# A change to a kernel

A Trainium2 kernel in raw Bass for eight cores. Each change is traced through the code before it is run; then its result is given, and at the end why.

## The inputs

From the reference program:

~~~python
kernel_name = 'mk_seq_postln_d1_jaxref_4096_555321'
def setup_inputs(seed: int = 0):
    np.random.seed(seed)
    _w = jnp.asarray
    def _L0_attn_setup():
        import jax, jax.numpy as jnp
        import numpy as np
        BLOCK_H = 32
        BLOCK_W = 32
        N_FEAT = 4096
        K_FEAT = 4096
        key = jax.random.key(seed)
        k1, k2, k3 = jax.random.split(key, 3)
        data = jax.random.normal(k1, (4, 1024, K_FEAT), dtype=jnp.float32)
        weight = jax.random.normal(k2, (N_FEAT, K_FEAT), dtype=jnp.float32) * 0.02
        nb, kb = (N_FEAT // BLOCK_H, K_FEAT // BLOCK_W)
        block_pattern = jax.random.randint(k3, (nb, kb), 0, 2, dtype=jnp.int32)
        mask = jnp.repeat(jnp.repeat(block_pattern, BLOCK_H, axis=0), BLOCK_W, axis=1)
        return {'data': data, 'weight': weight, 'mask': mask}
    _L0_attn_in = _L0_attn_setup()
    def _L0_ffn_setup():
        import jax, jax.numpy as jnp
        import numpy as np
        OUT, IN = (4096, 4096)
        PACKED = (OUT * IN + 1) // 2
        def _dequant_weight(weight_packed, scale, zero_point):
            low = (weight_packed & 15).astype(jnp.float32)
            high = (weight_packed >> 4 & 15).astype(jnp.float32)
            unpacked = jnp.stack([low, high], axis=1).reshape(-1)
            w = unpacked[:OUT * IN].reshape(OUT, IN)
            return (w - zero_point) * scale
        key = jax.random.key(seed)
        k1, k2, k3, k4, k5 = jax.random.split(key, 5)
        x = jax.random.normal(k1, (4, 2048, IN), dtype=jnp.float32)
        weight_packed = jax.random.randint(k2, (PACKED,), 0, 256, dtype=jnp.int32)
        scale = jax.random.uniform(k3, (OUT, 1), dtype=jnp.float32) * 0.01 + 0.0001
        zero_point = jax.random.uniform(k4, (OUT, 1), dtype=jnp.float32) * 8.0
        bias = jax.random.normal(k5, (OUT,), dtype=jnp.float32) * 0.02
        return {'x': x, 'weight_packed': weight_packed, 'scale': scale, 'zero_point': zero_point, 'bias': bias}
    _L0_ffn_in = _L0_ffn_setup()
    _d = {
        "L0_attn_data": _L0_attn_in["data"],
        "L0_attn_weight": _L0_attn_in["weight"],
        "L0_attn_mask": _L0_attn_in["mask"],
        "L0_ffn_weight_packed": _L0_ffn_in["weight_packed"],
        "L0_ffn_scale": _L0_ffn_in["scale"],
        "L0_ffn_zero_point": _L0_ffn_in["zero_point"],
        "L0_ffn_bias": _L0_ffn_in["bias"],
    }
    _x0 = _d["L0_attn_data"]
    _d["L0_attn_data"] = jax.random.normal(jax.random.fold_in(jax.random.key(seed), 1), (2, 4096, 4096), dtype=_x0.dtype)
    del _x0
    return _d
~~~

## The kernel

This version passes the check below. Parts that the changes do not touch are left out, as marked.

~~~python
import numpy as np
from contextlib import ExitStack
import concourse.bass as bass
import concourse.mybir as mybir
from concourse.bass_utils import run_bass_kernel_spmd
F32 = mybir.dt.float32
BF16 = mybir.dt.bfloat16
I32 = mybir.dt.int32
AF = mybir.ActivationFunctionType
ALU = mybir.AluOpType
AX = mybir.AxisListType
N_CORES = 8
KAPPA = 0.5 ** 0.5
def build_program(D, SC):
    assert D == 4096 and SC == 1024
    C = 32
    HW = 512
    NV0 = 1
    NCG = 8
    NCH = 8
    nc = bass.Bass("TRN2", target_bir_lowering=False,
                   dynamic_dma_scratch_size=1024)
    t_xk = nc.dram_tensor("xk", [NCG, 128, 4 * SC], F32, kind="ExternalInput")
    t_w0 = nc.dram_tensor("w0", [NCG, 128, 512 * NV0], F32, kind="ExternalInput")
    t_w2 = nc.dram_tensor("w2", [8, 128, 1024], F32, kind="ExternalInput")
    t_w1 = nc.dram_tensor("w1", [C - NV0 - 2, 2, 128, 2048], F32, kind="ExternalInput")
    t_mk = nc.dram_tensor("mk", [C, 2, 128, 2048], I32, kind="ExternalInput")
    t_pk = nc.dram_tensor("pk", [NCH, 8, 64, 2048], I32, kind="ExternalInput")
    t_szb = nc.dram_tensor("szb", [NCH, 3 * HW], F32, kind="ExternalInput")
    t_sh = nc.dram_tensor("sh", [128, 1], I32, kind="ExternalInput")
    t_out = nc.dram_tensor("out", [SC, D], F32, kind="ExternalOutput")
    with ExitStack() as st_:
        E = st_.enter_context
        xbuf = E(nc.sbuf_tensor("xbuf", [128, 2 * C * HW], BF16))
        hbuf = E(nc.sbuf_tensor("hbuf", [128, 2 * C * HW], BF16))
        ring = E(nc.sbuf_tensor("ring", [128, 20480], F32))
        acc = E(nc.sbuf_tensor("acc", [128, 3072], F32))
        ones = E(nc.sbuf_tensor("ones", [128, 128], F32))
        invd = E(nc.sbuf_tensor("invd", [128, 1], F32))
        one1 = E(nc.sbuf_tensor("one1", [128, 1], F32))
        epsk = E(nc.sbuf_tensor("epsk", [128, 1], F32))
        bmr = E(nc.sbuf_tensor("bmr", [128, 2 * 2 * C], F32))
        bm = E(nc.sbuf_tensor("bm", [128, 4 * C], F32))
        shs = E(nc.sbuf_tensor("shs", [128, 1], I32))
        epsc = E(nc.sbuf_tensor("epsc", [128, 1], F32))
        mv1 = E(nc.sbuf_tensor("mv1", [128, 16], F32))
        nv1 = E(nc.sbuf_tensor("nv1", [128, 8], F32))
        rr1 = E(nc.sbuf_tensor("rr1", [128, 8], F32))
        esum = E(nc.sbuf_tensor("esum", [128, 8], F32))
        st2 = E(nc.sbuf_tensor("st2", [128, 128], F32))
        red2 = E(nc.sbuf_tensor("red2", [128, 16], F32))
        mv2 = E(nc.sbuf_tensor("mv2", [128, 16], F32))
        nv2 = E(nc.sbuf_tensor("nv2", [128, 8], F32))
        rr2 = E(nc.sbuf_tensor("rr2", [128, 8], F32))
        nm2 = E(nc.sbuf_tensor("nm2", [128, 8], F32))
        ring_bf = ring.bitcast(BF16)
        ring_i = ring.bitcast(I32)
        hst = hbuf.bitcast(F32)
# ... lines 59 to 61 left out
        ps = [E(nc.psum_tensor("ps%d" % i, [128, HW], F32)) for i in range(8)]
        RB_WM, RB_WR, RB_MR = 0, 32768, 57344
        def f32_at(byte, n):
            return ring[:, byte // 4: byte // 4 + n]
        def i32_at(byte, n):
            return ring_i[:, byte // 4: byte // 4 + n]
        def bf_at(byte, n):
            return ring_bf[:, byte // 2: byte // 2 + n]
        def wm_w(v, c):
            o = 4096 * (v % 4) + 128 * c
            return ring_bf[:, o: o + 128]
        def xt(h, c):
            o = C * HW * h + HW * c
            return xbuf[:, o: o + HW]
        def ht(h, v):
            o = C * HW * h + HW * v
            return hbuf[:, o: o + HW]
        def slab(v):
            return bf_at(RB_WR + 1024 * v, HW) if v < 24 else bf_at(1024 * (v - 24), HW)
        def slab4(k):
            return bf_at(RB_WR + 4096 * k, 4 * HW) if k < 6 else bf_at(4096 * (k - 6), 4 * HW)
        def hct(j, n):
            o = 2 * D * (j // 2) + 2 * HW * n + j % 2
            return bass.AP(xbuf, o, [[2 * C * HW, 128], [2, HW]])
        def x2_cols(j, c0, cn):
            o = 2 * D * (j // 2) + 2 * c0 + j % 2
            return bass.AP(xbuf, o, [[2 * C * HW, 128], [2, cn]])
        def h_tok(h, v, j):
            o = C * HW * h + HW * v + 256 * (j // 2) + j % 2
            return bass.AP(hbuf, o, [[2 * C * HW, 128], [2, 128]])
        def acc_tok(o, j):
            return bass.AP(acc, o + 256 * (j // 2) + j % 2, [[3072, 128], [2, 128]])
        def stg_at(k):
            return 24576 // 4 + 1024 * (k % 2)
        def tmp(t):
            return f32_at(8192 + 2048 * t, HW)
        def fout(j, half):
            b = RB_MR if j % 2 == 0 else 16384
            return f32_at(b + 8192 * half, 2048)
        def out_cols(j, c0, cn):
            return bass.AP(t_out, D * (256 * (j // 2) + j % 2) + c0, [[2 * D, 128], [1, cn]])
        def bcrow(n, r):
            o = 1536 * (n % 2) + HW * r
            return acc[:, o: o + HW]
        def acc_s(h):
            return acc[:, HW * h: HW * (h + 1)]
        def acc_q(h):
            return acc[:, SC + HW * h: SC + HW * (h + 1)]
        def acc_e(h):
            o = 2 * D * h + 3584
            return x_f[:, o: o + HW]
        def acc_e_tok(h, j):
            o = 2 * D * h + 3584 + 256 * (j // 2) + j % 2
            return bass.AP(x_f, o, [[C * HW, 128], [2, 128]])
        def sqb(i):
            return acc[:, 2 * SC + HW * (i % 2): 2 * SC + HW * (i % 2 + 1)]
        def ures(n, j):
            return f32_at(16384 + 2048 * (j % 4), HW) if n < NCH - 1 else tmp(2 + j % 2)
        def tslot(n, j):
            return j % 4 if n < NCH - 1 else j % 2
        def junk(t):
            return bf_at(8192 + 2048 * t, HW)
        def idx(v, h):
            if v < C - 4:
                return 2 * v + h
            return 2 * (C - 4) + 4 * h + (v - (C - 4))
        vh = sorted(((v, h) for v in range(C) for h in range(2)), key=lambda a: idx(*a))
        NWC = NCG + 8 + 2 * (C - NV0 - 2)
        def wchunk(v, j):
            return NCG + 4 * (v - NV0) + j if v < NV0 + 2 else NCG + 8 + 2 * (v - NV0 - 2) + j
        ACT_MASKS = (8, 9)
        def nred(i):
            return i + 1 - sum(1 for k in ACT_MASKS if k <= i)
        def w0_at(g):
            return RB_WR + 2048 * (g % 4)
        def w2_at(j):
            return RB_WR + (8192 + 4096 * j) % 24576
        def wslot(v, j):
            return (2 * (v - NV0 - 2) + j + 2) % 3
        def wturn(v, j):
            return (2 * (v - NV0 - 2) + j) // 3
        def bank1(v, h):
            return (2 * v + h) % 8
        BANK2 = (2, 4, 6, 1, 5, 7, 0, 3)
        def sem(name):
            return E(nc.semaphore(name))
# ... lines 148 to 157 left out
        q_out = [sem("q_out%d" % i) for i in range(4)]
        s_cst = sem("s_constants")
        s_az = sem("s_acc_zeroed")
        s_red = sem("s_mask_reduced")
# ... lines 162 to 166 left out
        s_g1 = sem("s_gemm1")
        s_ev = sem("s_h_evicted")
        s_sq = sem("s_h_squared")
        s_as = sem("s_acc_sum")
        s_aq = sem("s_acc_squares")
        s_mb = sem("s_mean_bcast")
        s_st = sem("s_stats_columns")
        s_sc = sem("s_stats_scaled")
        s_nv = sem("s_negvar1")
        s_ln = sem("s_logvar1")
        s_r = sem("s_rstd1")
        s_cen = sem("s_h_centered")
        s_ea = sem("s_acc_centered")
        s_em = sem("s_centered_cols")
        s_es = sem("s_centered_sum")
# ... lines 182 to 184 left out
        s_cast = sem("s_slab_cast")
        s_slab = sem("s_slab_free")
        s_g2 = sem("s_gemm2")
        s_a, s_b, s_c, s_x2 = sem("s_epi_scaled"), sem("s_epi_zero"), sem("s_epi_res"), sem("s_epi_x2")
        s_q2 = sem("s_squares2")
        s_red2, s_mv2, s_nv2 = sem("s_sums2"), sem("s_means2"), sem("s_negvar2")
        s_ln2, s_r2, s_nm2 = sem("s_logvar2"), sem("s_rstd2"), sem("s_shift2")
        s_fa, s_fv = sem("s_final_scalar"), sem("s_final_vector")
        blk = E(nc.Block())
        @blk.sync
        def _(e):
            def load_mask(i):
                if i - 3 in ACT_MASKS:
                    e.wait_ge(s_ra, 2 * (i - 3 - ACT_MASKS[0]) + 2)
                elif i >= 3:
                    e.wait_ge(s_red, nred(i - 3))
                e.dma_start(out=i32_at(RB_MR + 8192 * (i % 3), 2048),
                            in_=t_mk.ap()[i // 2, i % 2]).then_inc(q_m[i % 3], 16)
            def load_x(g):
                if g >= 4:
                    e.wait_ge(s_xc, g - 3)
                if g < NCG - 1:
                    e.dma_start(out=hst[:, 4096 * (g % 4): 4096 * (g % 4 + 1)],
                                in_=t_xk.ap()[g]).then_inc(q_x[g % 4], 16)
                else:
                    for k in range(4):
                        o = 4096 * (g % 4) + 1024 * k
                        e.dma_start(out=hst[:, o: o + 1024],
                                    in_=t_xk.ap()[g][:, 1024 * k: 1024 * (k + 1)]
                                    ).then_inc(q_xl[k], 16)
            def load_w0(g):
                if g >= 4:
                    e.wait_ge(s_wf, g - 3)
                e.dma_start(out=f32_at(w0_at(g), 512), in_=t_w0.ap()[g]).then_inc(q_w0[g % 4], 16)
            def load_w_quarter(j):
                if j >= 4:
                    e.wait_ge(s_wf, (NCG, NCG, NCG + 1, NCG + 2)[j - 4])
                e.dma_start(out=f32_at(w2_at(j), 1024), in_=t_w2.ap()[j]).then_inc(q_w2[j], 16)
            def load_w(v, j):
                i = 2 * (v - NV0 - 2) + j
                s = wslot(v, j)
                e.wait_ge(s_wf, (NCG + 4, NCG + 6, NCG + 8)[i] if i < 3 else NCG + 8 + i - 2)
                e.dma_start(out=f32_at(RB_WR + 8192 * s, 2048),
                            in_=t_w1.ap()[v - NV0 - 2, j]).then_inc(q_w[s], 16)
            def load_rows(n):
                if n < 2:
                    e.wait_ge(s_st, 2)
                    e.wait_ge(s_mb, 2)
                    e.wait_ge(s_aq, 2 * C)
                else:
                    e.wait_ge(s_x2, 8 * (n - 1))
                e.dma_start(out=acc[:, 1536 * (n % 2): 1536 * (n % 2 + 1)],
                            in_=bass.AP(t_szb, 1536 * n, [[0, 128], [1, 1536]])
                            ).then_inc(q_bc[n % 2], 16)
# ... lines 239 to 283 left out
            for j in range(7):
                for half in range(2):
                    e.wait_ge(s_fv if half == 0 else s_fa, j + 1)
                    e.dma_start(out=out_cols(j, 2048 * half, 2048),
                                in_=fout(j, half)).then_inc(q_out[2 * (j % 2) + half], 16)
# ... lines 289 to 292 left out
            for i in range(4):
                e.wait_ge(q_out[i], 64 if i < 2 else 80)
        @blk.gpsimd
        def _(e):
            e.memset(acc[:, 0: 2 * SC], 0.0).then_inc(s_az, 1)
            e.wait_ge(s_az, 1)
            def add_stats(i):
                v, h = vh[i]
                e.wait_ge(s_ev, i + 1)
                if v > 0:
                    e.wait_ge(s_as, idx(v - 1, h) + 1)
                e.tensor_tensor(acc_s(h), acc_s(h), ht(h, v), ALU.add).then_inc(s_as, 1)
                e.wait_ge(s_sq, i + 1)
                if v > 0:
                    e.wait_ge(s_aq, idx(v - 1, h) + 1)
                e.tensor_tensor(acc_q(h), acc_q(h), sqb(i), ALU.add).then_inc(s_aq, 1)
            def add_centered(h, v):
                e.wait_ge(s_cen, C * h + v + 1)
                if v == 1:
                    e.wait_ge(s_g1, 60 + 4 * h)
                    e.tensor_tensor(acc_e(h), ht(h, 0), ht(h, 1), ALU.add).then_inc(s_ea, 1)
                else:
                    e.wait_ge(s_ea, (C - 1) * h + v - 1)
                    e.tensor_tensor(acc_e(h), acc_e(h), ht(h, v), ALU.add).then_inc(s_ea, 1)
            def scale_zero(n):
                e.wait_ge(q_bc[n % 2], 16 * (n // 2 + 1))
                e.tensor_tensor(bcrow(n, 1), bcrow(n, 1), bcrow(n, 0), ALU.mult).then_inc(s_zs, 1)
            for i in range(2 * C - 4):
                add_stats(i)
            cuts = (1, 6, 11, 12, C)
            for t in range(4):
                add_stats(2 * C - 4 + t)
                for v in range(cuts[t], cuts[t + 1]):
                    add_centered(0, v)
            scale_zero(0)
            for v in range(1, C):
                add_centered(1, v)
            for n in range(1, NCH):
                scale_zero(n)
        @blk.vector
        def _(e):
            def reduce_mask(i):
                e.wait_ge(q_m[i % 3], 16 * (i // 3 + 1))
                src = i32_at(RB_MR + 8192 * (i % 3), 2048).rearrange("p (b n) -> p b n", b=2)
                e.tensor_reduce(bmr[:, 2 * i: 2 * i + 2], src, AX.X, ALU.add).then_inc(s_red, 1)
                e.wait_ge(s_red, nred(i))
                e.tensor_scalar(bm[:, 2 * i: 2 * i + 2], bmr[:, 2 * i: 2 * i + 2],
                                0.0, None, ALU.is_gt).then_inc(s_bm, 1)
            def block_mask(i):
                e.wait_ge(s_ra, 2 * (i - ACT_MASKS[0]) + 2)
                e.tensor_scalar(bm[:, 2 * i: 2 * i + 2], bmr[:, 2 * i: 2 * i + 2],
                                0.0, None, ALU.is_gt).then_inc(s_bm, 1)
            def cast_x(g):
                e.wait_ge(q_x[g % 4], 16 * (g // 4 + 1))
                dst = bass.AP(xbuf, 4 * g * HW,
                              [[2 * C * HW, 128], [HW, 4], [C * HW, 2], [1, HW]])
                src = hst[:, 4096 * (g % 4): 4096 * (g % 4 + 1)].rearrange(
                    "p (c h s) -> p c h s", h=2, s=HW)
                e.tensor_copy(dst, src).then_inc(s_xc, 1)
            def cast_x_last(k):
                e.wait_ge(q_xl[k], 16)
                dst = bass.AP(xbuf, (4 * (NCG - 1) + k) * HW,
                              [[2 * C * HW, 128], [C * HW, 2], [1, HW]])
                o = 4096 * ((NCG - 1) % 4) + 1024 * k
                src = hst[:, o: o + 1024].rearrange("p (h s) -> p h s", s=HW)
                e.tensor_copy(dst, src).then_inc(s_xc, 1)
            def regroup_x(h, q):
                e.wait_ge(s_xc, NCG + 3)
                o = C * HW // 2 * h + 64 * q
                pat = [[C * HW, 128], [1, 64], [HW // 2, C]]
                e.transpose(bass.AP(h_i, o, pat), bass.AP(x_i, o, pat)).then_inc(s_rt, 1)
            def evict(i):
                v, h = vh[i]
                e.wait_ge(s_g1, i + 1)
                e.wait_ge(s_rt, 4 * h + 4)
                e.tensor_tensor(ht(h, v), ps[bank1(v, h)][:, 0:HW], ht(h, v),
                                ALU.add).then_inc(s_ev, 1)
            def unpack(n, k):
                i = 8 * n + k
                e.wait_ge(q_pk[i % 3], 16 * (i // 3 + 1))
                t = i32_at(RB_MR + 8192 * (i % 3), 2048)
                e.tensor_scalar(t, t, shs[:, 0:1], 15, ALU.logical_shift_right,
                                ALU.bitwise_and).then_inc(s_un, 1)
            def center(h, v):
                e.wait_ge(s_mb, h + 1)
                m = ps[3 * h][:, 0:HW]
                if v == 0:
                    e.wait_ge(s_as, 60 + 4 * h)
                    e.wait_ge(s_sq, 60 + 4 * h)
                e.scalar_tensor_tensor(ht(h, v), ht(h, v), KAPPA, m, ALU.mult,
                                       ALU.subtract).then_inc(s_cen, 1)
            def turn_h(n, h):
                k = 2 * n + h
                e.wait_ge(s_cen, C * h + 4 * n + 4)
                if k < 2:
                    e.wait_ge(s_g1, 2 * C)
                else:
                    e.wait_ge(q_tr[k - 2], 256)
                e.transpose(bass.AP(ring_i, stg_at(k), [[20480, 128], [32, 4], [128, 8], [1, 32]]),
                            bass.AP(h_i, C * HW // 2 * h + HW // 2 * 4 * n,
                                    [[C * HW, 128], [256, 4], [32, 8], [1, 32]])
                            ).then_inc(s_tp, 1)
            def stats1(h):
                b = ps[2] if h == 0 else ps[5]
                e.wait_ge(s_st, h + 1)
                e.tensor_copy(mv1[:, 8 * h: 8 * h + 8], b[:, 0:8]).then_inc(s_sc, 1)
                e.wait_ge(s_sc, 3 * h + 1)
                e.tensor_tensor(nv1[:, 4 * h: 4 * h + 4], mv1[:, 8 * h: 8 * h + 4],
                                mv1[:, 8 * h: 8 * h + 4], ALU.mult).then_inc(s_sc, 1)
                e.wait_ge(s_sc, 3 * h + 2)
                e.tensor_tensor(nv1[:, 4 * h: 4 * h + 4], nv1[:, 4 * h: 4 * h + 4],
                                mv1[:, 8 * h + 4: 8 * h + 8], ALU.subtract).then_inc(s_sc, 1)
            def centered_sum(h):
                e.wait_ge(s_em, h + 1)
                b = ps[BANK2[4 * h]]
                e.tensor_copy(esum[:, 4 * h: 4 * h + 4], b[:, 0:4]).then_inc(s_es, 1)
            def epi_scale(n, j):
                i = 8 * n + j
                e.wait_ge(s_g2, i + 1)
                e.wait_ge(q_bc[n % 2], 16 * (n // 2 + 1))
                e.wait_ge(s_r, j // 4 + 1)
                if n == NCH - 1:
                    e.wait_ge(s_q2, 8 * n if j < 2 else i - 1)
                elif i >= 4:
                    e.wait_ge(s_q2, i - 3)
                e.scalar_tensor_tensor(tmp(tslot(n, j)), ps[BANK2[j]][:, 0:HW], rr1[:, j: j + 1],
                                       bcrow(n, 0), ALU.mult, ALU.mult).then_inc(s_a, 1)
            def epi_zero(n, j):
                i = 8 * n + j
                if n == NCH - 1 and j < 2:
                    e.wait_ge(s_q2, 8 * n)
                elif n == NCH - 1:
                    e.wait_ge(s_x2, i - 1)
                elif i >= 4:
                    e.wait_ge(s_x2, i - 3)
                e.wait_ge(s_es, j // 4 + 1)
                e.wait_ge(s_zs, n + 1)
                e.wait_ge(q_tr[2 * n + j // 4], 256)
                e.scalar_tensor_tensor(ures(n, j), bcrow(n, 1), esum[:, j: j + 1], hct(j, n),
                                       ALU.mult, ALU.subtract, reverse1=True).then_inc(s_b, 1)
            def epi_res(n, j):
                e.wait_ge(s_b, 8 * n + j + 1)
                e.wait_ge(s_r, j // 4 + 1)
                e.scalar_tensor_tensor(ures(n, j), ures(n, j), rr1[:, j: j + 1], bcrow(n, 2),
                                       ALU.mult, ALU.add).then_inc(s_c, 1)
            def epi_x2(n, j):
                e.wait_ge(s_a, 8 * n + j + 1)
                e.wait_ge(s_c, 8 * n + j + 1)
                e.scalar_tensor_tensor(hct(j, n), tmp(tslot(n, j)), 1.0, ures(n, j),
                                       ALU.mult, ALU.add,
                                       accum_out=st2[:, 16 * j + n: 16 * j + n + 1]
                                       ).then_inc(s_x2, 1)
            def scale_group(n, g):
                for j in range(4 * g, 4 * g + 4):
                    epi_scale(n, j)
            def residual_group(n, g):
                for j in range(4 * g, 4 * g + 4):
                    epi_zero(n, j)
                for j in range(4 * g, 4 * g + 4):
                    epi_res(n, j)
            def x2_group(n, g):
                for j in range(4 * g, 4 * g + 4):
                    epi_x2(n, j)
            def stats2(j):
                e.wait_ge(s_q2, 8 * 7 + j + 1)
                e.wait_ge(s_x2, 8 * 7 + j + 1)
                e.tensor_reduce(red2[:, 2 * j: 2 * j + 2],
                                st2[:, 16 * j: 16 * j + 16].rearrange("p (k n) -> p k n", k=2),
                                AX.X, ALU.add).then_inc(s_red2, 1)
                e.wait_ge(s_red2, j + 1)
                e.tensor_scalar(mv2[:, 2 * j: 2 * j + 2], red2[:, 2 * j: 2 * j + 2],
                                -1.0 / D, None, ALU.mult).then_inc(s_mv2, 1)
                e.wait_ge(s_mv2, j + 1)
                e.scalar_tensor_tensor(nv2[:, j: j + 1], mv2[:, 2 * j: 2 * j + 1],
                                       mv2[:, 2 * j: 2 * j + 1], mv2[:, 2 * j + 1: 2 * j + 2],
                                       ALU.mult, ALU.add).then_inc(s_nv2, 1)
            def finish_cols(j, c0, cn):
                e.wait_ge(s_r2, j + 1)
                if j == 0:
                    e.wait_ge(s_cast, 64)
                if j >= 2:
                    e.wait_ge(q_out[2 * (j % 2)], 16 * (j // 2))
                e.tensor_scalar(fout(j, 0)[:, c0: c0 + cn], x2_cols(j, c0, cn),
                                mv2[:, 2 * j: 2 * j + 1], rr2[:, j: j + 1],
                                ALU.add, ALU.mult).then_inc(s_fv, 1)
            e.memset(ones[:], KAPPA / D).then_inc(s_cst, 1)
            e.memset(invd[:], 1.0 / D).then_inc(s_cst, 1)
            e.memset(one1[:], 1.0).then_inc(s_cst, 1)
            e.memset(epsk[:], 1e-5 * KAPPA * KAPPA).then_inc(s_cst, 1)
            e.memset(epsc[:], 1e-5).then_inc(s_cst, 1)
            for i in range(2 * NV0):
                reduce_mask(i)
            for g in range(NCG):
                if g == NCG - 1:
                    reduce_mask(2)
                    reduce_mask(3)
                    for k in range(4):
                        cast_x_last(k)
                else:
                    cast_x(g)
            regroup_x(0, 0)
# ... lines 494 to 537 left out
            evict(61)
            unpack(0, 6)
            unpack(0, 7)
            for v in range(9, 18):
                center(0, v)
            evict(62)
            stats1(0)
            for v in range(18, 27):
                center(0, v)
            evict(63)
            for v in range(27, C):
                center(0, v)
            for v in range(C):
                if v == 16:
                    stats1(1)
                center(1, v)
            turn_h(0, 0)
            turn_h(0, 1)
            for n in range(NCH - 1):
                if n > 0:
                    scale_group(n - 1, 1)
# ... lines 559 to 580 left out
                unpack(n + 1, 5)
                unpack(n + 1, 6)
                unpack(n + 1, 7)
            n = NCH - 1
            scale_group(n - 1, 1)
            x2_group(n - 1, 1)
            epi_zero(n, 0)
            epi_res(n, 0)
            for j in range(8):
                epi_scale(n, j)
                epi_x2(n, j)
                if j < 7:
                    epi_zero(n, j + 1)
                stats2(j)
                if j < 7:
                    epi_res(n, j + 1)
# ... lines 597 to 600 left out
        def _(e):
            def mask_w0(cg):
                e.wait_ge(q_w0[cg % 4], 16 * (cg // 4 + 1))
                e.wait_ge(s_bm, 2)
                for b in range(4):
                    src = f32_at(w0_at(cg) + 512 * b, 128).rearrange("p (c n) -> p c n", n=32)
                    dst = bass.AP(ring_bf, 512 * cg + 32 * b, [[40960, 128], [128, 4], [1, 32]])
                    i = e.mul(dst, src, bm[:, b: b + 1])
                i.then_inc(s_wf, 1)
            def mask_quarter(j):
                v = 1 + j // 4
                e.wait_ge(s_bm, 2 * v + 2)
                e.wait_ge(q_w2[j], 16)
                for b in range(4):
                    src = f32_at(w2_at(j) + 1024 * b, 256).rearrange("p (c n) -> p c n", n=32)
                    dst = bass.AP(ring_bf, 4096 + 1024 * j + 32 * b, [[40960, 128], [128, 8], [1, 32]])
                    i = e.mul(dst, src, bm[:, 4 * v + b: 4 * v + b + 1])
                i.then_inc(s_wf, 1)
# ... lines 619 to 632 left out
            def sum_mask(i):
                e.wait_ge(q_m[i % 3], 16 * (i // 3 + 1))
                for b in range(2):
                    o = RB_MR + 8192 * (i % 3) + 4096 * b
                    e.activation(f32_at(o, 1024), i32_at(o, 1024), AF.Copy,
                                 accum_out=bmr[:, 2 * i + b: 2 * i + b + 1]).then_inc(s_ra, 1)
            def square(i):
                v, h = vh[i]
                e.wait_ge(s_ev, i + 1)
                if i >= 2:
                    e.wait_ge(s_aq, i - 1)
                e.activation(sqb(i), ht(h, v), AF.Square).then_inc(s_sq, 1)
            def load_packed(i):
                if i < 3:
                    e.wait_ge(s_red, nred(2 * C - 1))
                else:
                    e.wait_ge(s_cast, i - 2)
                e.dma_start(out=i32_at(RB_MR + 8192 * (i % 3), 2048),
                            in_=bass.AP(t_pk, i * 64 * 2048,
                                        [[2048, 64], [0, 2], [1, 2048]])
                            ).then_inc(q_pk[i % 3], 16)
            def cast(n, k):
                i = 8 * n + k
                e.wait_ge(s_un, i + 1)
                if n == 0:
                    e.wait_ge(s_wf, NWC)
                    if k >= 6:
                        e.wait_ge(s_g1, 61)
                elif k < 7:
                    e.wait_ge(s_slab, 7 * (n - 1) + k + 1)
                else:
                    e.wait_ge(s_g2, 8 * n)
                e.copy(slab4(k), i32_at(RB_MR + 8192 * (i % 3), 2048)).then_inc(s_cast, 1)
                if i + 3 < 8 * NCH:
                    load_packed(i + 3)
            def rstd1(h):
                e.wait_ge(s_sc, 3 * h + 3)
                e.activation(nv1[:, 4 * h: 4 * h + 4], nv1[:, 4 * h: 4 * h + 4], AF.Ln,
                             bias=epsk[:], scale=-KAPPA * KAPPA).then_inc(s_ln, 1)
                e.wait_ge(s_ln, h + 1)
                e.activation(rr1[:, 4 * h: 4 * h + 4], nv1[:, 4 * h: 4 * h + 4], AF.Exp,
                             scale=-0.5).then_inc(s_r, 1)
            def square2(n, j):
                e.wait_ge(s_x2, 8 * n + j + 1)
                e.activation(junk(tslot(n, j)), hct(j, n), AF.Square,
                             accum_out=st2[:, 16 * j + 8 + n: 16 * j + 9 + n]).then_inc(s_q2, 1)
            e.wait_ge(s_cst, 5)
            for cg in range(NCG):
                mask_w0(cg)
            for j in range(8):
                mask_quarter(j)
            mask_w(3)
            sum_mask(8)
            sum_mask(9)
            mask_w(4)
            for u in range(C - 5):
                square(2 * u)
                square(2 * u + 1)
                if u + 5 < C:
                    mask_w(u + 5)
            for i in range(3):
                load_packed(i)
            square(54)
            square(55)
            square(56)
            square(57)
            cast(0, 0)
            square(58)
            cast(0, 1)
            cast(0, 2)
            square(59)
            for k in range(3, 6):
                cast(0, k)
            square(60)
            square(61)
            cast(0, 6)
            cast(0, 7)
            square(62)
            rstd1(0)
            square(63)
            rstd1(1)
            for n in range(NCH - 1):
                if n > 0:
                    for t in range(4):
                        square2(n - 1, 4 + t)
                for k in range(5):
# ... lines 719 to 721 left out
                for k in range(5, 8):
                    cast(n + 1, k)
            for t in range(4):
                square2(NCH - 2, 4 + t)
            def rstd2(j):
                e.wait_ge(s_nv2, j + 1)
                e.activation(nv2[:, j: j + 1], nv2[:, j: j + 1], AF.Ln,
                             bias=epsc[:], scale=-1.0).then_inc(s_ln2, 1)
                e.wait_ge(s_ln2, j + 1)
                e.activation(rr2[:, j: j + 1], nv2[:, j: j + 1], AF.Exp,
                             scale=-0.5).then_inc(s_r2, 1)
                e.wait_ge(s_r2, j + 1)
                e.mul(nm2[:, j: j + 1], rr2[:, j: j + 1],
                      mv2[:, 2 * j: 2 * j + 1]).then_inc(s_nm2, 1)
            def finish_half(j, c0, cn):
                e.wait_ge(s_nm2, j + 1)
                if j == 1:
                    e.wait_ge(q_tr[14], 256)
                    e.wait_ge(q_tr[15], 256)
                if j >= 2:
                    e.wait_ge(q_out[2 * (j % 2) + 1], 16 * (j // 2))
                e.activation(fout(j, 1)[:, c0: c0 + cn], x2_cols(j, 2048 + c0, cn), AF.Identity,
                             bias=nm2[:, j: j + 1], scale=rr2[:, j: j + 1]).then_inc(s_fa, 1)
            for j in range(8):
                square2(NCH - 1, j)
# ... lines 747 to 756 left out
        def _(e):
            def g1(v, c, h):
                i = e.matmul(ps[bank1(v, h)][:, 0:HW], wm_w(v, c), xt(h, c),
                             start=(c == 0), stop=(c == C - 1), skip_group_check=True)
                if c == C - 1:
                    i.then_inc(s_g1, 1)
            def run1(v, h):
                if v >= 4:
                    e.wait_ge(s_ev, idx(v - 4, h) + 1)
                for c in range(C):
                    if h == 0:
                        nc_ = 8 if v < NV0 + 2 else 16
                        if c % nc_ == 0:
                            e.wait_ge(s_wf, wchunk(v, c // nc_) + 1)
                    g1(v, c, h)
            def mean_bcast(h):
                e.wait_ge(s_as, 60 + 4 * h)
                e.matmul(ps[3 * h][:, 0:HW], ones[:], acc_s(h), start=True, stop=True,
                         skip_group_check=True).then_inc(s_mb, 1)
            def stat_cols(h):
                b = ps[2] if h == 0 else ps[5]
                e.wait_ge(s_aq, 60 + 4 * h)
                for k in range(2):
                    for j in range(4):
                        i = e.matmul(b[:, 4 * k + j: 4 * k + j + 1],
                                     acc_tok(SC * k + HW * h, j),
                                     invd[:, 0:1], start=True, stop=True,
                                     skip_group_check=True)
                i.then_inc(s_st, 1)
            def sum_cols(h):
                b = ps[BANK2[4 * h]]
                e.wait_ge(s_ea, (C - 1) * (h + 1))
                e.wait_ge(s_a, 4 * h + 1)
                for j in range(4):
                    i = e.matmul(b[:, j: j + 1], acc_e_tok(h, j),
                                 one1[:], start=True, stop=True, skip_group_check=True)
                i.then_inc(s_em, 1)
            def g2(n, j, v):
                h = j // 4
                i = e.matmul(ps[BANK2[j]][:, 0:HW], h_tok(h, v, j % 4), slab(v),
                             start=(v == 0), stop=(v == C - 1), skip_group_check=True)
                if v == C - 1:
                    i.then_inc(s_g2, 1)
                return i
            def keep_busy(n):
                for t in range(n):
                    e.matmul(ps[7][:, 0:HW], wm_w(0, t % 24), xt(t % 2, t % 24),
                             start=True, stop=True, skip_group_check=True)
            e.wait_ge(s_cst, 5)
            for cg in range(NCG):
                if cg == NCG - 1:
                    keep_busy(16)
                e.wait_ge(s_xc, cg + 1)
                e.wait_ge(s_wf, cg + 1)
                if cg < NCG - 1:
                    for c in range(4 * cg, 4 * cg + 4):
                        for v in range(NV0):
                            for h in range(2):
                                g1(v, c, h)
                else:
                    for c in range(4 * cg, 4 * cg + 4):
                        e.wait_ge(s_xc, NCG + c % 4)
                        for h in range(2):
                            g1(0, c, h)
                        if c < C - 1:
                            keep_busy(5)
            for i in range(2 * NV0, 61):
                run1(*vh[i])
            mean_bcast(0)
            run1(*vh[61])
            stat_cols(0)
            run1(*vh[62])
            run1(*vh[63])
            for n in range(NCH - 1):
                for g in range(2):
                    for v in range(C):
                        if g == 0 and v % 4 == 0:
                            e.wait_ge(s_cast, 8 * n + v // 4 + 1)
                        if n == 0:
                            e.wait_ge(s_cen, C * g + v + 1)
                        for t in range(4):
                            j = 4 * g + t
                            if v == 0:
                                if n > 0:
                                    e.wait_ge(s_a, 8 * (n - 1) + j + 1)
                                    if n == 1 and t == 0:
                                        e.wait_ge(s_es, g + 1)
                                elif g == 0:
                                    e.wait_ge(s_sc, 1)
                                    e.wait_ge(s_ev, 61)
                                else:
                                    e.wait_ge(s_sc, 4)
                                    e.wait_ge(s_ev, 64)
                                    if t == 3:
                                        e.wait_ge(s_cen, 2 * C)
                            i = g2(n, j, v)
                        if g == 1 and v % 4 == 3 and v < C - 1:
                            i.then_inc(s_slab, 1)
                        if n == 0 and g == 0 and v == 5:
                            mean_bcast(1)
                        if n == 0 and g == 0 and v == 9:
                            stat_cols(1)
                        if n == 0 and g == 1 and v == 8:
                            sum_cols(0)
                        if n == 1 and g == 0 and v == 30:
                            sum_cols(1)
            n = NCH - 1
            for j in range(8):
                e.wait_ge(s_a, 8 * (n - 1) + j + 1)
                for v in range(C):
                    if j == 0 and v % 4 == 0:
                        e.wait_ge(s_cast, 8 * n + v // 4 + 1)
                    g2(n, j, v)
    return nc
def host_prepare(D, SC, x, W, mask, packed, scale, zp, bias, n_cores):
    C = 32
# ... lines 873 to 886 left out
    szb = np.ascontiguousarray(
        np.stack([scale.reshape(-1), zp.reshape(-1), bias.reshape(-1)]).reshape(3, 8, 4, 4, 32).transpose(1, 0, 3, 2, 4)
    ).reshape(8, 1536).astype(np.float32, copy=False)
    sh = np.ascontiguousarray(((np.arange(128) % 2) * 4).astype(np.int32).reshape(128, 1))
    shared = dict(w0=w0, w2=w2, w1=w1, mk=mk, pk=pk, szb=szb, sh=sh)
    in_maps = []
    for cix in range(n_cores):
        xT = x[SC * cix: SC * (cix + 1)].T
        m = dict(shared)
        m["xk"] = np.ascontiguousarray(
            xT.reshape(128, 8, 4, SC)[kbp].transpose(1, 0, 2, 3)).reshape(8, 128, 4 * SC)
        in_maps.append(m)
    return in_maps
def kernel(L0_attn_data, L0_attn_weight, L0_attn_mask, L0_ffn_weight_packed,
           L0_ffn_scale, L0_ffn_zero_point, L0_ffn_bias):
    D = L0_attn_weight.shape[0]
    B, S, _ = L0_attn_data.shape
    SC = B * S // N_CORES
    x = np.ascontiguousarray(np.asarray(L0_attn_data, dtype=np.float32).reshape(B * S, D))
    in_maps = host_prepare(
        D, SC, x, np.asarray(L0_attn_weight, np.float32),
        np.asarray(L0_attn_mask), np.asarray(L0_ffn_weight_packed, np.int32),
        np.asarray(L0_ffn_scale, np.float32), np.asarray(L0_ffn_zero_point, np.float32),
# ... lines 910 to 916 left out
~~~

## The check

Each version is built for the chip and then run in the instruction-level simulator with its race detector on. The run must end, and the outputs must be finite and agree with the reference within bounds. A version can fail by a data race, a semaphore race, a deadlock, NaN or inf, wrong values, a read of memory that it has not written, or a refusal by the build. The simulator fills memory that was never written with NaN and refuses most reads of bytes that still belong to an earlier tile.

## Change 1, to the kernel above

~~~diff
--- before.py
+++ after.py
@@ -42,13 +42,13 @@
         bmr = E(nc.sbuf_tensor("bmr", [128, 2 * 2 * C], F32))
         bm = E(nc.sbuf_tensor("bm", [128, 4 * C], F32))
         shs = E(nc.sbuf_tensor("shs", [128, 1], I32))
-        epsc = E(nc.sbuf_tensor("epsc", [128, 1], F32))
-        mv1 = E(nc.sbuf_tensor("mv1", [128, 16], F32))
         nv1 = E(nc.sbuf_tensor("nv1", [128, 8], F32))
         rr1 = E(nc.sbuf_tensor("rr1", [128, 8], F32))
         esum = E(nc.sbuf_tensor("esum", [128, 8], F32))
         st2 = E(nc.sbuf_tensor("st2", [128, 128], F32))
         red2 = E(nc.sbuf_tensor("red2", [128, 16], F32))
+        mvp = E(nc.sbuf_tensor("mvp", [128, 16], F32))
+        eps7 = E(nc.sbuf_tensor("eps7", [128, 8], F32))
         mv2 = E(nc.sbuf_tensor("mv2", [128, 16], F32))
         nv2 = E(nc.sbuf_tensor("nv2", [128, 8], F32))
         rr2 = E(nc.sbuf_tensor("rr2", [128, 8], F32))
@@ -171,8 +171,8 @@
         s_aq = sem("s_acc_squares")
         s_mb = sem("s_mean_bcast")
         s_st = sem("s_stats_columns")
-        s_sc = sem("s_stats_scaled")
-        s_nv = sem("s_negvar1")
+        s_ms = sem("s_mean_squared")
+        s_va = sem("s_acc_variance")
         s_ln = sem("s_logvar1")
         s_r = sem("s_rstd1")
         s_cen = sem("s_h_centered")
@@ -188,6 +188,7 @@
         s_a, s_b, s_c, s_x2 = sem("s_epi_scaled"), sem("s_epi_zero"), sem("s_epi_res"), sem("s_epi_x2")
         s_q2 = sem("s_squares2")
         s_red2, s_mv2, s_nv2 = sem("s_sums2"), sem("s_means2"), sem("s_negvar2")
+        s_mvp, s_e7 = sem("s_means2_partial"), sem("s_eps_squares2")
         s_ln2, s_r2, s_nm2 = sem("s_logvar2"), sem("s_rstd2"), sem("s_shift2")
         s_fa, s_fv = sem("s_final_scalar"), sem("s_final_vector")
         blk = E(nc.Block())
@@ -306,6 +307,10 @@
                 if v > 0:
                     e.wait_ge(s_aq, idx(v - 1, h) + 1)
                 e.tensor_tensor(acc_q(h), acc_q(h), sqb(i), ALU.add).then_inc(s_aq, 1)
+            def take_mean_square(h):
+                e.wait_ge(s_ms, h + 1)
+                e.wait_ge(s_aq, 60 + 4 * h)
+                e.tensor_tensor(acc_q(h), acc_q(h), acc_s(h), ALU.subtract).then_inc(s_va, 1)
             def add_centered(h, v):
                 e.wait_ge(s_cen, C * h + v + 1)
                 if v == 1:
@@ -322,8 +327,12 @@
             cuts = (1, 6, 11, 12, C)
             for t in range(4):
                 add_stats(2 * C - 4 + t)
+                if t == 1:
+                    take_mean_square(0)
                 for v in range(cuts[t], cuts[t + 1]):
                     add_centered(0, v)
+                    if v == 16:
+                        take_mean_square(1)
             scale_zero(0)
             for v in range(1, C):
                 add_centered(1, v)
@@ -392,16 +401,6 @@
                             bass.AP(h_i, C * HW // 2 * h + HW // 2 * 4 * n,
                                     [[C * HW, 128], [256, 4], [32, 8], [1, 32]])
                             ).then_inc(s_tp, 1)
-            def stats1(h):
-                b = ps[2] if h == 0 else ps[5]
-                e.wait_ge(s_st, h + 1)
-                e.tensor_copy(mv1[:, 8 * h: 8 * h + 8], b[:, 0:8]).then_inc(s_sc, 1)
-                e.wait_ge(s_sc, 3 * h + 1)
-                e.tensor_tensor(nv1[:, 4 * h: 4 * h + 4], mv1[:, 8 * h: 8 * h + 4],
-                                mv1[:, 8 * h: 8 * h + 4], ALU.mult).then_inc(s_sc, 1)
-                e.wait_ge(s_sc, 3 * h + 2)
-                e.tensor_tensor(nv1[:, 4 * h: 4 * h + 4], nv1[:, 4 * h: 4 * h + 4],
-                                mv1[:, 8 * h + 4: 8 * h + 8], ALU.subtract).then_inc(s_sc, 1)
             def centered_sum(h):
                 e.wait_ge(s_em, h + 1)
                 b = ps[BANK2[4 * h]]
@@ -453,19 +452,29 @@
             def x2_group(n, g):
                 for j in range(4 * g, 4 * g + 4):
                     epi_x2(n, j)
-            def stats2(j):
-                e.wait_ge(s_q2, 8 * 7 + j + 1)
-                e.wait_ge(s_x2, 8 * 7 + j + 1)
+            def partial2(j):
+                e.wait_ge(s_q2, 8 * 6 + j + 1)
+                e.wait_ge(s_x2, 8 * 6 + j + 1)
                 e.tensor_reduce(red2[:, 2 * j: 2 * j + 2],
-                                st2[:, 16 * j: 16 * j + 16].rearrange("p (k n) -> p k n", k=2),
+                                st2[:, 16 * j: 16 * j + 16].rearrange(
+                                    "p (k n) -> p k n", k=2)[:, :, 0: 7],
                                 AX.X, ALU.add).then_inc(s_red2, 1)
                 e.wait_ge(s_red2, j + 1)
-                e.tensor_scalar(mv2[:, 2 * j: 2 * j + 2], red2[:, 2 * j: 2 * j + 2],
-                                -1.0 / D, None, ALU.mult).then_inc(s_mv2, 1)
+                e.tensor_scalar(mvp[:, 2 * j: 2 * j + 2], red2[:, 2 * j: 2 * j + 2],
+                                -1.0 / D, None, ALU.mult).then_inc(s_mvp, 1)
+                e.wait_ge(s_mvp, j + 1)
+                e.tensor_scalar(eps7[:, j: j + 1], mvp[:, 2 * j + 1: 2 * j + 2],
+                                -1.0, 1e-5, ALU.mult, ALU.add).then_inc(s_e7, 1)
+            def stats2(j):
+                e.wait_ge(s_x2, 8 * 7 + j + 1)
+                e.wait_ge(s_e7, j + 1)
+                e.tensor_scalar(mv2[:, 2 * j: 2 * j + 1], st2[:, 16 * j + 7: 16 * j + 8],
+                                -1.0 / D, mvp[:, 2 * j: 2 * j + 1],
+                                ALU.mult, ALU.add).then_inc(s_mv2, 1)
                 e.wait_ge(s_mv2, j + 1)
                 e.scalar_tensor_tensor(nv2[:, j: j + 1], mv2[:, 2 * j: 2 * j + 1],
-                                       mv2[:, 2 * j: 2 * j + 1], mv2[:, 2 * j + 1: 2 * j + 2],
-                                       ALU.mult, ALU.add).then_inc(s_nv2, 1)
+                                       mv2[:, 2 * j: 2 * j + 1], eps7[:, j: j + 1],
+                                       ALU.mult, ALU.subtract, reverse1=True).then_inc(s_nv2, 1)
             def finish_cols(j, c0, cn):
                 e.wait_ge(s_r2, j + 1)
                 if j == 0:
@@ -479,7 +488,6 @@
             e.memset(invd[:], 1.0 / D).then_inc(s_cst, 1)
             e.memset(one1[:], 1.0).then_inc(s_cst, 1)
             e.memset(epsk[:], 1e-5 * KAPPA * KAPPA).then_inc(s_cst, 1)
-            e.memset(epsc[:], 1e-5).then_inc(s_cst, 1)
             for i in range(2 * NV0):
                 reduce_mask(i)
             for g in range(NCG):
@@ -541,15 +549,12 @@
             for v in range(9, 18):
                 center(0, v)
             evict(62)
-            stats1(0)
             for v in range(18, 27):
                 center(0, v)
             evict(63)
             for v in range(27, C):
                 center(0, v)
             for v in range(C):
-                if v == 16:
-                    stats1(1)
                 center(1, v)
             turn_h(0, 0)
             turn_h(0, 1)
@@ -584,6 +589,8 @@
             n = NCH - 1
             scale_group(n - 1, 1)
             x2_group(n - 1, 1)
+            for j in range(8):
+                partial2(j)
             epi_zero(n, 0)
             epi_res(n, 0)
             for j in range(8):
@@ -666,17 +673,21 @@
                 if i + 3 < 8 * NCH:
                     load_packed(i + 3)
             def rstd1(h):
-                e.wait_ge(s_sc, 3 * h + 3)
-                e.activation(nv1[:, 4 * h: 4 * h + 4], nv1[:, 4 * h: 4 * h + 4], AF.Ln,
-                             bias=epsk[:], scale=-KAPPA * KAPPA).then_inc(s_ln, 1)
+                e.wait_ge(s_st, h + 1)
+                e.activation(nv1[:, 4 * h: 4 * h + 4], ps[5][:, 4 * h: 4 * h + 4], AF.Ln,
+                             bias=epsk[:], scale=KAPPA * KAPPA).then_inc(s_ln, 1)
                 e.wait_ge(s_ln, h + 1)
                 e.activation(rr1[:, 4 * h: 4 * h + 4], nv1[:, 4 * h: 4 * h + 4], AF.Exp,
                              scale=-0.5).then_inc(s_r, 1)
+            def square_mean(h):
+                e.wait_ge(s_mb, h + 1)
+                e.activation(acc_s(h), ps[3 * h][:, 0:HW], AF.Square,
+                             scale=(D / 128.0) ** 0.5 / KAPPA).then_inc(s_ms, 1)
             def square2(n, j):
                 e.wait_ge(s_x2, 8 * n + j + 1)
                 e.activation(junk(tslot(n, j)), hct(j, n), AF.Square,
                              accum_out=st2[:, 16 * j + 8 + n: 16 * j + 9 + n]).then_inc(s_q2, 1)
-            e.wait_ge(s_cst, 5)
+            e.wait_ge(s_cst, 4)
             for cg in range(NCG):
                 mask_w0(cg)
             for j in range(8):
@@ -704,12 +715,14 @@
             for k in range(3, 6):
                 cast(0, k)
             square(60)
+            square_mean(0)
             square(61)
             cast(0, 6)
             cast(0, 7)
             square(62)
+            square(63)
+            square_mean(1)
             rstd1(0)
-            square(63)
             rstd1(1)
             for n in range(NCH - 1):
                 if n > 0:
@@ -725,10 +738,11 @@
                 square2(NCH - 2, 4 + t)
             def rstd2(j):
                 e.wait_ge(s_nv2, j + 1)
-                e.activation(nv2[:, j: j + 1], nv2[:, j: j + 1], AF.Ln,
-                             bias=epsc[:], scale=-1.0).then_inc(s_ln2, 1)
+                e.wait_ge(s_q2, 8 * 7 + j + 1)
+                e.activation(rr2[:, j: j + 1], st2[:, 16 * j + 15: 16 * j + 16], AF.Ln,
+                             bias=nv2[:, j: j + 1], scale=1.0 / D).then_inc(s_ln2, 1)
                 e.wait_ge(s_ln2, j + 1)
-                e.activation(rr2[:, j: j + 1], nv2[:, j: j + 1], AF.Exp,
+                e.activation(rr2[:, j: j + 1], rr2[:, j: j + 1], AF.Exp,
                              scale=-0.5).then_inc(s_r2, 1)
                 e.wait_ge(s_r2, j + 1)
                 e.mul(nm2[:, j: j + 1], rr2[:, j: j + 1],
@@ -774,14 +788,13 @@
                 e.matmul(ps[3 * h][:, 0:HW], ones[:], acc_s(h), start=True, stop=True,
                          skip_group_check=True).then_inc(s_mb, 1)
             def stat_cols(h):
-                b = ps[2] if h == 0 else ps[5]
-                e.wait_ge(s_aq, 60 + 4 * h)
-                for k in range(2):
-                    for j in range(4):
-                        i = e.matmul(b[:, 4 * k + j: 4 * k + j + 1],
-                                     acc_tok(SC * k + HW * h, j),
-                                     invd[:, 0:1], start=True, stop=True,
-                                     skip_group_check=True)
+                e.wait_ge(s_va, h + 1)
+                e.wait_ge(s_ev, 63)
+                for j in range(4):
+                    i = e.matmul(ps[5][:, 4 * h + j: 4 * h + j + 1],
+                                 acc_tok(SC + HW * h, j),
+                                 invd[:, 0:1], start=True, stop=True,
+                                 skip_group_check=True)
                 i.then_inc(s_st, 1)
             def sum_cols(h):
                 b = ps[BANK2[4 * h]]
@@ -802,7 +815,7 @@
                 for t in range(n):
                     e.matmul(ps[7][:, 0:HW], wm_w(0, t % 24), xt(t % 2, t % 24),
                              start=True, stop=True, skip_group_check=True)
-            e.wait_ge(s_cst, 5)
+            e.wait_ge(s_cst, 4)
             for cg in range(NCG):
                 if cg == NCG - 1:
                     keep_busy(16)
@@ -824,7 +837,6 @@
                 run1(*vh[i])
             mean_bcast(0)
             run1(*vh[61])
-            stat_cols(0)
             run1(*vh[62])
             run1(*vh[63])
             for n in range(NCH - 1):
@@ -842,10 +854,9 @@
                                     if n == 1 and t == 0:
                                         e.wait_ge(s_es, g + 1)
                                 elif g == 0:
-                                    e.wait_ge(s_sc, 1)
                                     e.wait_ge(s_ev, 61)
                                 else:
-                                    e.wait_ge(s_sc, 4)
+                                    e.wait_ge(s_ln, 2)
                                     e.wait_ge(s_ev, 64)
                                     if t == 3:
                                         e.wait_ge(s_cen, 2 * C)
@@ -854,7 +865,9 @@
                             i.then_inc(s_slab, 1)
                         if n == 0 and g == 0 and v == 5:
                             mean_bcast(1)
-                        if n == 0 and g == 0 and v == 9:
+                        if n == 0 and g == 0 and v == 12:
+                            stat_cols(0)
+                        if n == 0 and g == 0 and v == 24:
                             stat_cols(1)
                         if n == 0 and g == 1 and v == 8:
                             sum_cols(0)
~~~

### Trace

1. The diff, in order.
- Tensors: `epsc`, `mv1` go; `mvp` [128,16] and `eps7` [128,8] come.
- Semaphores: `s_sc`, `s_nv` become `s_ms`, `s_va`; `s_mvp`, `s_e7` are added.
- Pool: `take_mean_square(h)` rewrites `acc_q(h)`, at t == 1 and after `add_centered(0, 16)`.
- Vector: `stats1` is removed; `partial2` and a new `stats2` touch `red2`, `mvp`, `eps7`, `mv2`, `nv2`; the `epsc` memset goes.
- Scalar: `rstd1` reads `ps[5]`; `square_mean(h)` reads `ps[3 * h]` and writes `acc_s(h)`; `rstd2` reads `st2`, `nv2`; `s_cst` waits become 4.
- PE: `stat_cols` writes only `ps[5]`, at v == 12 and v == 24; the g == 0 start drops `s_sc`, g == 1 waits `s_ln` 2.

2. Space: printed tensors are 131072 (`xbuf`, `hbuf`) + 81920 + 12288 + 512 = 225792 bytes. The small ones add about 2080 with 32-byte padding, so 227872. The limit is about 229376 - 1024 = 228352. Net growth is 28 bytes before padding. On the printed allocations it fits.

3. First-norm arithmetic. `ones` is KAPPA/D, so `ps[3 * h]` holds KAPPA*mean. `scale=(D / 128.0) ** 0.5 / KAPPA` gives mean²·D/128 on each partition. `acc_q - acc_s`, summed over 128 partitions by `invd` = 1/D, gives E[h²] - mean². `Ln(KAPPA² var + epsk)` is positive-signed, matching the new sign. Values are right.

4. Does `square_mean` overwrite `acc_s` too early? idx(31,0) = 59, so `mean_bcast(0)` waits `s_as` 60, the last half-0 sum. `s_mb` 1 comes on that matmul's completion. `add_stats(60..63)` touch half 1 only. For h=1 the wait is 64, then `s_mb` 2. The old reader `acc_tok(SC * k + ...)` with k=0 is gone. Closed.

5. `take_mean_square(0)` waits `s_ms` 1 and `s_aq` 60; (1) waits 2 and 64. PE reads `acc_q` after `s_va` h+1. `load_rows(0)` and (1) overwrite `acc` after `s_st` 2, `s_mb` 2 and `s_aq` 64; `s_st` 2 lies behind both subtractions and column reads. Closed.

6. Deadlock? Scalar: `square(60)`, `square_mean(0)` (`s_mb` 1, issued on PE before run1(61)), `square(61)`, casts 6 and 7, `square(62)`, `square(63)`, `square_mean(1)`. The last needs `mean_bcast(1)` at v == 5, which needs `s_as` 64, `s_cast` 2 and `s_cen` 6. Pool reaches `add_stats(63)` after `add_centered(0, 11)`, needing `s_cen` 12, and Vector has center(0,9..17) before evict(62). Its squares precede `square_mean(1)`. PE then stops at v == 12 for `s_va` 1, met at t == 1, and at v == 24 for `s_va` 2, after Pool's v=16 addition, needing `s_cen` 17. `rstd1` follows, then g=1 opens on `s_ln` 2. No cycle.

7. PSUM reuse against older data. Bank 5's last gemm1 use is 2v+h = 61, v=30, h=1, idx 62; `e.wait_ge(s_ev, 63)` closes it. Banks 2, 4, 6, 1 finish by idx 60, closed by `s_ev` 61. With no statistics in bank 2, the dropped `s_sc` wait is not needed. Bank 0's Scalar read is behind `s_va` 1, which PE waited for; bank 3's is behind `s_va` 2. Bank 5 at g=1 is behind both Ln reads. Closed.

8. Second norm. `partial2` sums columns 0..6 and 8..14 after `s_q2` and `s_x2` 48+j+1. `eps7` = sumsq7/D + 1e-5. `mv2` = -mean in column 2j; column 2j+1 is neither written nor read in printed lines. `reverse1=True`, as in `epi_zero` (residual minus zero term), gives nv2 = eps7 - mean². `Ln(st2[15]/D + nv2)` is var+eps; the `s_q2` wait now sits in `rstd2`, before column 15 is read. In-place `rr2` waits `s_ln2`. `square2(6, ...)` itself waits only for earlier `s_x2`, and the casts ahead of it on Scalar wait for earlier work, so `partial2` cannot stall. Operands are SBUF fp32 and `[P,1]` scalars. Closed.

9. `s_cst`: four memsets remain, both printed waits are 4. `epsc`, `mv1`, `s_sc` have no printed reader left.

10. Does anything share a bank across engines now? `stat_cols(0)` writes `ps[5]` columns 0..3 and increments `s_st` to 1. Scalar's `rstd1(0)` waits only `s_st` 1 and reads `ps[5][:, 0:4]`. PE's `stat_cols(1)` writes columns 4..7 after `s_va` 2 and `s_ev` 63. `s_va` 2 needs `s_ms` 2, from `square_mean(1)`, which comes before `rstd1(0)` on Scalar; so it does not cover that read. No PE wait between v == 12 and v == 24 depends on `s_ln`: they are `s_cast`, `s_cen`, `s_va`, `s_ev`. The read and the write of bank 5, all partitions, are unordered. The Trainium skill's PSUM page says a TensorE write with a ScalarE read in one bank × quadrant collides even at disjoint columns. In time they are likely apart: 12 × 4 matmuls of 512 columns lie between. A detector working by ordering reports it; one working by bytes or by overlap may not.

11. A second pair: `center(0, v)` on Vector and `square_mean(0)` on Scalar both read `ps[0]`, each gated by `s_mb` 1, with no order between them. Center(0,9) follows unpack(0,7) and evict(61); earlier centers are in left-out lines. The same holds for `ps[3]`: `center(1, v)` and `square_mean(1)` both gated by `s_mb` 2. The same page counts ScalarE-read with VectorE-read as a collision. No bytes are modified, so a plain read/write rule would pass it.

12. Weighing: arithmetic, initialisation, space and progress close. What stays open is bank sharing: bank 5, PE write against Scalar read, unordered on every schedule, and banks 0 and 3, read by two engines. The forecast is a PSUM bank conflict, with real doubt about whether disjoint columns are reported. If it passes, the riskiest access is `rstd1(0)` on `ps[5]`, whose bytes are covered by `e.wait_ge(s_st, h + 1)`.

Verdict before the run: it fails with a data race (chance of passing: 46 in 100).

### Result

The version failed with a data race.

~~~text
PsumBankConflict: PSUM bank conflict (core 0): Activation READ(ps0) and the earlier DVE READ(ps0) both use PSUM bank 0, partitions 0-31, and nothing orders them: the earlier instruction is DVE instruction #225 and engine Activation is only synchronized with DVE instructions through #216.
Prior Instruction I-1760 : DVE TensorScalarPtr out=[dt.bfloat16@hbuf_set+4096:[[32768, 128], [1, 512]]] in=[dt.bfloat16@hbuf_set+4096:[[32768, 128], [1, 512]], 0.7071067811865476, dt.float32@ps0_set:[[512, 128], [1, 512]]] op0=AluOpType.mult reverse0=False op1=AluOpType.subtract reverse1=False apply_transpose=False is_tensor_scalar_addr=False is_scalar_tensor_tensor=True is_tensor_tensor_scan=False negate_second_output=False  update:S[s_h_centered]++1
Current Instruction I-3858 : ACT Activation out=[dt.float32@acc_set:[[3072, 128], [1, 512]]] in=[dt.float32@ps0_set:[[512, 128], [1, 512]], 0, 8, 0] func=ActivationFunctionType.Square  update:S[s_mean_squared]++1
~~~

## Trying a fix

Step 11 found it: the DVE read is `center(0, 8)` (`hbuf_set+4096`, 512 per tile) and the Activation read is `square_mean(0)`. A repair can order both halves' squares before their `center` reads. Step 10's `rstd1(0)` against `stat_cols(1)` in bank 5 needs ordering too.

~~~diff
--- before.py
+++ after.py
@@ -389,4 +389,5 @@
                     e.wait_ge(s_as, 60 + 4 * h)
                     e.wait_ge(s_sq, 60 + 4 * h)
+                    e.wait_ge(s_ms, h + 1)
                 e.scalar_tensor_tensor(ht(h, v), ht(h, v), KAPPA, m, ALU.mult,
                                        ALU.subtract).then_inc(s_cen, 1)
@@ -674,5 +675,5 @@
                     load_packed(i + 3)
             def rstd1(h):
-                e.wait_ge(s_st, h + 1)
+                e.wait_ge(s_st, 2)
                 e.activation(nv1[:, 4 * h: 4 * h + 4], ps[5][:, 4 * h: 4 * h + 4], AF.Ln,
                              bias=epsk[:], scale=KAPPA * KAPPA).then_inc(s_ln, 1)
@@ -713,8 +714,8 @@
             cast(0, 2)
             square(59)
+            square_mean(0)
             for k in range(3, 6):
                 cast(0, k)
             square(60)
-            square_mean(0)
             square(61)
             cast(0, 6)
~~~

Each `square_mean(h)` now directly follows the square that brings `s_sq` to 60 or 64 and waits only for `s_mb`; `center(h, 0)` already waits for both, so `s_ms` adds no cycle. `stat_cols(1)` depends on no `rstd1`, so `s_st` 2 is reachable and orders bank 5. No tensor or count changes. The main doubt is a fault hidden behind the first, in the second norm or left-out lines. Chance of passing: 86 in 100.

The patched version passed the check.

The run confirms that the patched version passes; it was not run on a chip. The new `s_ms` wait before `center(h, 0)` cures the clash in banks 0 and 3, and `s_st` 2 orders bank 5. Given up: `center` beside `square_mean`, `rstd1(0)` before `stat_cols(1)`, and `square(60)` and casts 3 to 5 ahead of the `s_mb` 1 wait. No run tested a hunk alone, so the need for the bank 5 hunk is not proven.

## Why change 1 failed

The deciding rule is in the message: two engines on one PSUM bank and the same partitions need an order, reads included. The Trainium skill's PSUM page agrees on ScalarE-read with VectorE-read.

Before the change, `stats1` did the mean arithmetic on Vector from banks 2 and 5, and in the printed lines only Vector read the means in banks 0 and 3.

A chip would be harmed whenever the reads overlap: the page reports error 1004 and wrong data.

The trace in hindsight. The forecast of a bank conflict was right. Step 11 holds the cause. Step 12 ranked bank 5 first; the run stopped on bank 0. Steps 10 and 11 hold, though step 11 rested partly on left-out lines for the centers before v=9.

The result settles that the detector counts reads against reads. The message speaks of bank and partitions, not bytes, so the disjoint-column pair of step 10 would likely be reported too; no run shows it. The patched version orders that pair by `s_st` 2, and the `ps[3]` pair by the wait for `s_ms` 2 in `center(1, 0)`.

To carry over. When a change lets a second engine read or write a PSUM bank that another engine uses on the same partitions, look for a chain of waits that orders the two accesses, two reads included; a shared wait on the producer does not order them.
